# A change to a kernel

A Trainium2 kernel in Tile. Each change is traced through the code before it is run; then its result is given, and at the end why.

## The inputs

From the reference program:

~~~python
kernel_name = 'mk_adj_resnorm_d2_adj_64_36567a'
def setup_inputs(seed: int = 0):
    np.random.seed(seed)
    _w = jnp.asarray
    def _rec_inputs():
        import jax
        import jax.numpy as jnp
        _gk = jax.random.key(seed)
        x = -0.0002928 + 1 * jax.random.normal(jax.random.fold_in(_gk, 1), (8, 2048, 64), jnp.float32)
        _w = (1.0 + jnp.arange(2048, dtype=jnp.float32)) ** -0.5
        _w = _w / _w.mean()
        _pij = jnp.clip(0.00390625 * _w[:, None] * _w[None, :], 0.0, 1.0)
        _a = jax.random.uniform(jax.random.fold_in(_gk, 2), (2048, 2048)) < _pij
        _a = jnp.logical_or(_a, jnp.swapaxes(_a, -1, -2))
        _a = jnp.logical_or(_a, jnp.eye(2048, dtype=bool))
        _af = _a.astype(jnp.float32)
        _af = _af / jnp.maximum(_af.sum(-1, keepdims=True), 1.0)
        adj = _af
        return x, adj
    x, adj = _rec_inputs()
    def _L0_gnn_setup():
        import jax, jax.numpy as jnp
        import numpy as np
        key = jax.random.key(seed)
        ks = jax.random.split(key, 5)
        B, N, IN, OUT, K, D = (32, 2048, 64, 64, 3, 16)
        x = jax.random.normal(ks[0], (B, N, IN), dtype=jnp.float32)
        A = jax.random.uniform(ks[1], (N, N), dtype=jnp.float32)
        A = A / jnp.sum(A, axis=-1, keepdims=True)
        embedding = jax.random.normal(ks[2], (N, D), dtype=jnp.float32) * 0.3
        weight = jax.random.normal(ks[3], (D, K, IN, OUT), dtype=jnp.float32) * 0.1
        bias = jax.random.normal(ks[4], (D, OUT), dtype=jnp.float32) * 0.1
        return {'x': x, 'A': A, 'embedding': embedding, 'weight': weight, 'bias': bias}
    _L0_gnn_all = _L0_gnn_setup()
    _L0_gnn_in = {k: v for k, v in _L0_gnn_all.items() if k in ('embedding', 'weight', 'bias', )}
    del _L0_gnn_all
    def _L1_gnn_setup():
        import jax, jax.numpy as jnp
        import numpy as np
        CHEB_K = 3
        EMBED_DIM = 16
        DIM_IN = 64
        DIM_OUT = 64
        key = jax.random.key(seed)
        k1, k2, k3, k4, k5 = jax.random.split(key, 5)
        B, N, C, D = (32, 2048, DIM_IN, EMBED_DIM)
        x = jax.random.normal(k1, (B, N, C), dtype=jnp.float32)
        node_embeddings = jax.random.normal(k2, (N, D), dtype=jnp.float32)
        lap = jax.random.normal(k3, (N, N), dtype=jnp.float32) / jnp.sqrt(jnp.float32(N))
        weights_pool = jax.random.normal(k4, (D, CHEB_K + 1, C, DIM_OUT), dtype=jnp.float32) * 0.05
        bias_pool = jax.random.normal(k5, (D, DIM_OUT), dtype=jnp.float32) * 0.05
        return {'x': x, 'node_embeddings': node_embeddings, 'lap': lap, 'weights_pool': weights_pool, 'bias_pool': bias_pool}
    _L1_gnn_all = _L1_gnn_setup()
    _L1_gnn_in = {k: v for k, v in _L1_gnn_all.items() if k in ('node_embeddings', 'weights_pool', 'bias_pool', )}
    del _L1_gnn_all
    return {
        "x": x,
        "adj": adj,
        "L0_gnn_embedding": _L0_gnn_in["embedding"],
        "L0_gnn_weight": _L0_gnn_in["weight"],
        "L0_gnn_bias": _L0_gnn_in["bias"],
        "L1_gnn_node_embeddings": _L1_gnn_in["node_embeddings"],
        "L1_gnn_weights_pool": _L1_gnn_in["weights_pool"],
        "L1_gnn_bias_pool": _L1_gnn_in["bias_pool"],
    }
~~~

## The kernel

This version passes the check below. Parts that the changes do not touch are left out, as marked.

~~~python
from contextlib import ExitStack
from itertools import islice
import concourse.bass as bass
import concourse.tile as tile
from concourse import mybir
from concourse.masks import make_identity
from concourse._compat import with_exitstack
F32 = mybir.dt.float32
F32R = mybir.dt.float32r
AF = mybir.ActivationFunctionType
ALU = mybir.AluOpType
AX = mybir.AxisListType
P = 128
N = 2048
B = 8
C = 64
D = 16
NJ = N // P
BC = B * C
NB = 256
NBLK = N // NB
SB = NB // P
BQ = BC // P
GROUPS = NB * B // P
LN_EPS = 1e-5
V0 = C // 2
V1 = C // 4
class Pinned:
    def __init__(self, tc, engine):
        self._tc, self._engine = tc, engine
    def __getattr__(self, name):
        f = getattr(self._engine, name)
        def call(*args, **kwargs):
            return self._tc.keep_in_program_order(f(*args, **kwargs))
        return call
@with_exitstack
def two_graph_layers(ctx: ExitStack, tc: tile.TileContext, x, x_t, adj_b, adj_q, layers, out):
    nc = tc.nc
    PSUM = bass.MemoryType.PSUM
    pe, dve, act, pool = (Pinned(tc, e) for e in (nc.tensor, nc.vector, nc.scalar, nc.gpsimd))
    sp = Pinned(tc, nc.sync)
    const = ctx.enter_context(tc.tile_pool(name="const", bufs=1))
    feat = ctx.enter_context(tc.tile_pool(name="feat", bufs=1))
    stream = ctx.enter_context(tc.tile_pool(name="stream", bufs=4))
    wgt = ctx.enter_context(tc.tile_pool(name="wgt", bufs=1))
    two = ctx.enter_context(tc.tile_pool(name="two", bufs=2))
    one = ctx.enter_context(tc.tile_pool(name="one", bufs=1))
    three = ctx.enter_context(tc.tile_pool(name="three", bufs=3))
    small = ctx.enter_context(tc.tile_pool(name="small", bufs=2))
    dram = ctx.enter_context(tc.tile_pool(name="dram", bufs=1, space=bass.MemoryType.DRAM))
    ps_acc = ctx.enter_context(tc.tile_pool(name="ps_acc", bufs=2, space=PSUM))
    ps_big = ctx.enter_context(tc.tile_pool(name="ps_big", bufs=3, space=PSUM))
    def heads(t):
        return t.rearrange("p (b c) -> p b c", b=B)
    def big(name):
        return ps_big.tile([P, 2, 512], F32, tag="big", name=name)
    def copy(i, dst, src):
        if i % 2:
            act.activation(dst, src, AF.Copy)
        else:
            dve.tensor_copy(dst, src)
    x_all = feat.tile([P, NJ, BC], F32, tag="x", name="x")
    X = [x_all[:, j, :] for j in range(NJ)]
    u_all = feat.tile([P, NJ, BC], F32, tag="u", name="u")
    U = [u_all[:, j, :] for j in range(NJ)]
    def halves(a, h, lo):
        dve.tensor_copy(h, a)
        dve.tensor_tensor(lo, a, h.bitcast(F32), op=ALU.subtract)
        return h.bitcast(F32), lo.bitcast(F32)
    def units(x):
        return x.rearrange("p j x -> p (j x)").rearrange("p (v x) -> p v x", v=8)
    raw_weights, written = {}, set()
    def load_weights(li, kk, c, room=None):
        part = slice(8 * c, 8 * c + 8)
        a = room[0] if room else one.tile([P, 8, P], F32, tag="sq", name="wraw")
        act.dma_start(out=a, in_=layers[li][1][kk][:, part, :])
        third = None
        if kk == 0:
            third = room[1] if room else three.tile([P, 8, C], F32, tag="f2k", name="wthird")
            act.dma_start(out=third, in_=layers[li][2][:, part, :])
        raw_weights[li, kk, c] = a, third
    for c, slabs in enumerate((range(13), range(13, NJ), (), ())):
        for j in slabs:
            act.dma_start(out=X[j], in_=x[j * P:(j + 1) * P, :])
        load_weights(0, 0, c, (units(u_all[:, 4 + 3 * c:6 + 3 * c, :]), units(u_all[:, 6 + 3 * c:7 + 3 * c, :])))
    raw = []
    for li, (emb_t, _, _, bias) in enumerate(layers):
        e = two.tile([P, NB], F32, tag="acc", name="eraw")
        pool.dma_start(out=e, in_=emb_t.rearrange("d (c n) -> (d c) n", c=NBLK))
        b = three.tile([D, C], F32, tag="f2k", name="braw")
        pool.dma_start(out=b, in_=bias)
        raw.append((e, b))
    idle = one.tile([P, P], F32, tag="wsplit", name="idle")
    dve.memset(idle, 0.0)
    ps = big("pi")
    for _ in range(7):
        pe.matmul(ps[:, 0, 0:P], idle, idle, start=True, stop=True)
    ident = const.tile([P, P], F32, tag="ident", name="ident")
    make_identity(nc, ident)
    w_room = wgt.tile([P, NB * C], F32, tag="w", name="w")
    eps = const.tile([P, 1], F32, tag="eps", name="eps")
    nc.vector.memset(eps, LN_EPS)
    mask = const.tile([P, 4], F32, tag="mask", name="mask")
    e2 = [const.tile([P, NB], F32R, tag=f"e2{i}", name=f"e2{i}") for i in range(2)]
    e25 = const.tile([P, NB], F32R, tag="e25", name="e25")
    bst = [const.tile([P, C], F32R, tag=f"bst{i}", name=f"bst{i}") for i in range(2)]
    s1 = const.tile([P, N], F32R, tag="s1", name="s1")
    for t in (*bst, s1):
        nc.gpsimd.memset(t.bitcast(F32), 0.0)
    cst = const.tile([P, NJ], F32, tag="cst", name="cst")
    inv = const.tile([P, NJ, 2], F32, tag="inv", name="inv")
    estk = []
    for li, (e, b) in enumerate(raw):
        hl = three.tile([P, 8, P], F32R, tag="wst", name="hl")
        eh = halves(e, hl[:, 0:2, :].rearrange("p a n -> p (a n)"), hl[:, 2:4, :].rearrange("p a n -> p (a n)"))
        hb = three.tile([D, 2, C], F32R, tag="f2k", name="hb")
        bh = halves(b, hb[:, 0, :], hb[:, 1, :])
        ed = dram.tile([4 * D, N], F32, tag=f"ed{li}", name=f"ed{li}")
        for q in range(4):
            pool.dma_start(out=ed[q * D:(q + 1) * D, :].rearrange("d (c n) -> (d c) n", c=NBLK), in_=eh[q % 2])
            pool.dma_start(out=bst[li][q * D:(q + 1) * D, :].bitcast(F32), in_=bh[q // 2])
        estk.append(ed)
    dve.tensor_reduce(mask, ident.rearrange("p (q n b) -> p n q b", q=4, n=4), AX.XY, ALU.add)
    wd = {k: [dram.tile([P, 8, P], F32, tag=f"wd{k}{c}", name=f"wd{k[0]}{k[1]}{c}") for c in range(v // 8)]
          for k, v in {(0, 0): V0, (0, 1): V1, (1, 0): V0, (1, 1): V0}.items()}
    def split_weights(part, li, kk, c, room=None):
        if part == 0:
# ... lines 128 to 133 left out
            s = room() if room else one.tile([P, 8, P], F32R, tag="row", name="wsplit")
            dve.tensor_copy(s, a)
            raw_weights[li, kk, c] = a, s
            return
        a, s = raw_weights[li, kk, c]
        r = 32 if part == 1 else 96
        dve.tensor_tensor(s[r:r + 32, :, :], a[r:r + 32, :, :], s[r:r + 32, :, :].bitcast(F32), op=ALU.subtract)
        if part == 2:
            if (li, kk) == (0, 0):
                wst.ready.append(s)
            else:
                store_weights(li, kk, c)
    def store_weights(li, kk, c):
        pool.dma_start(out=wd[li, kk][c], in_=raw_weights[li, kk, c][1].bitcast(F32))
        written.add(((li, kk), c))
    bxd = {(li, j): dram.tile([NB * B, C], F32, tag=f"bx{li}{j}", name=f"bx{li}{j}")
           for li in range(2) for j in range(NBLK)}
    pd = {(li, j): dram.tile([P, GROUPS * C], F32, tag=f"pd{li}{j}", name=f"pd{li}{j}")
          for li in range(2) for j in range(NBLK)}
    x1d = [dram.tile([NB * B, C], F32, tag=f"x1d{j}", name=f"x1d{j}") for j in range(NBLK)]
    sd = [dram.tile([4, P, NJ // 2, P], F32, tag=f"sd{j}", name=f"sd{j}") for j in range(NBLK)]
    ud = [dram.tile([P, SB, BC], F32, tag=f"ud{j}", name=f"ud{j}") for j in range(NBLK)]
    zd = [dram.tile([C, NB, B], F32, tag=f"zd{j}", name=f"zd{j}") for j in range(NBLK)]
    cd = [dram.tile([2, SB, P], F32, tag=f"cd{j}", name=f"cd{j}") for j in range(NBLK)]
    def load_u(blocks):
        for j in blocks:
            sp.dma_start(out=u_all[:, 2 * j:2 * j + 2, :], in_=ud[j])
    def rows_of(t):
        return t.rearrange("(s p) o -> p s o", p=P)
    def load_s1():
        for q in range(4):
            pool.dma_start(out=s1[q * D:(q + 1) * D, :].bitcast(F32), in_=estk[1][(q // 2) * D:(q // 2 + 1) * D, :])
    plain = {("A0", 0), ("A0", 1), ("B0", 0), ("A1", 0), ("Z1", 0)}
    factors = {1: (("quarter", (0, 0)), "A11", "B11"), 2: (("quarter", (0, 1)), "A12", "B21"), 3: (("sum", 3), "A12", "B22"),
               4: (("quarter", (1, 1)), "A22", "T4"), 5: (("sum", 0), "A21", "T1"), 6: (("sum", 1), "A22", "T2"),
               7: (("sum", 2), "A11", "T3")}
    orders = {("V1", 0): (1, 2, 3, 4, 7, 6, 5), ("V1", NBLK - 1): (1, 4, 7, 6, 5, 2, 3)}
    usual = (1, 4, 7, 2, 6, 5, 3)
    class Ahead:
        def __init__(self, bufs, new, load, order, written=None):
            self.bufs, self.new, self.load, self.written = bufs, new, load, written
            self.order, self.ready, self.held = list(order), [], 0
        def fill(self):
            while (len(self.ready) + self.held < self.bufs and self.order
                   and (self.written is None or self.order[0] in self.written)):
                t = self.new()
                self.load(t, self.order.pop(0))
                self.ready.append(t)
        def next(self):
            self.fill()
            return self.ready.pop(0)
    def load_adj(t, key):
        kind, j, i = key
        src = {"plain": lambda: adj_b[j][:, 4 * i:4 * i + 4, :], "quarter": lambda: adj_q[j][i],
               "sum": lambda: sd[j][i]}[kind]()
        if key == ("plain", 0, 0):
            for m in range(4):
                sp.dma_start(out=t[:, m * NB:(m + 1) * NB], in_=src[:, m, :])
        else:
            sp.dma_start(out=t, in_=src.rearrange("p k n -> p (k n)"))
    quarters = [("quarter", at) for at in ((0, 0), (1, 1), (1, 0), (0, 1))]
    adj = Ahead(4, lambda: stream.tile([P, 4 * NB], F32, tag="a", name="a"), load_adj,
                [key for phase in ("A0", "B0", "A1") for j in range(NBLK)
                 for key in ([("plain", j, i) for i in range(NJ // 4)] if (phase, j) in plain
                             else [(kind, j, i) for kind, i in (quarters if phase == "A0" else
                                                           [factors[p][0] for p in usual])])])
    def load_last_phase():
        adj.order += [(kind, j, i) for j in range(NBLK) for kind, i in (factors[p][0] for p in orders.get(("V1", j), usual))]
        adj.fill()
    wst = Ahead(3, lambda: three.tile([P, 8, P], F32R, tag="wst", name="wst"),
                lambda t, kc: sp.dma_start(out=t.bitcast(F32), in_=wd[kc[0]][kc[1]]),
                [(k, c) for k in ((0, 0), (0, 1), (1, 0), (1, 1)) for _ in range(NBLK)
                 for c in range((V1 if k == (0, 1) else V0) // 8)], written)
    class Stage:
        def __init__(self, n, phase, j):
            self.n, self.phase, self.j = n, phase, j
            self.li, self.kk = int(phase[1]), int(phase[0] != "A")
            self.half = phase == "B0"
            self.plain = (phase, j) in plain
            self.wide = phase == "Z1" and j >= 2
            self.narrow = phase == "Z1" and j == 1
            self.length = 64 if self.plain else 56
            self.units = C // 2 if self.half else C
            self.e2 = e2[n % 2]
            self.t = self.sq = None
            self.dev = {}
        def load_e(self):
            cols = slice(self.j * NB, (self.j + 1) * NB)
            if self.narrow:
                self.e2 = e25
            for h in range(2):
                pool.dma_start(out=self.e2[64 * h:64 * h + 64, :].bitcast(F32), in_=estk[self.li][:, cols])
            if self.phase == "Z1":
                self.c = (one.tile([P, 2, NB], F32, tag="wraw", name="c") if self.j == 2
                          else two.tile([P, 2, NB], F32, tag="c", name="c"))
                pool.dma_start(out=self.c, in_=cd[self.j].rearrange("k s p -> k (s p)").partition_broadcast(P))
        def load_acc(self):
            self.acc = two.tile([P, GROUPS, C], F32, tag="acc", name="acc")
            if self.kk == 0:
                pool.dma_start(out=self.acc, in_=rows_of(bxd[self.li, self.j]))
            else:
                pool.dma_start(out=self.acc, in_=pd[self.li, self.j].rearrange("p (s o) -> p s o", o=C))
        def features(self):
            if self.t is None:
                self.t = two.tile([P, NB, B], F32, tag="t", name="t")
            return self.t
        def load_xt(self):
            t = self.features()
            pool.dma_start(out=t[0:C, :, :], in_=x_t[:, self.j * NB:(self.j + 1) * NB, :])
        def bias(self):
            ps = big("pb")
            for s in range(SB):
                pe.matmul(ps[:, s, 0:C], self.e2[:, s * P:(s + 1) * P], bst[self.li], start=True, stop=True)
            for s in range(SB):
                j = SB * self.j + s
                bx = three.tile([P, BC], F32, tag="f2k", name="bx")
                dve.tensor_tensor(heads(bx), heads(X[j]), ps[:, s, None, 0:C].to_broadcast([P, B, C]), op=ALU.add)
                rows = bxd[self.li, self.j].rearrange("(n b) o -> n b o", b=B)[s * P:(s + 1) * P]
                pool.dma_start(out=rows, in_=heads(bx))
        def weights(self, g0, g1):
            if g0 == 0:
                self.w = w_room[:, 0:NB * self.units].rearrange("p (n o) -> p n o", n=NB)
            made = []
            for g in range(g0, g1):
                if g % 4 == 0:
                    self.ws = wst.next()
                ps = big("pw").rearrange("p h (v n) -> p h v n", n=NB)
                for i in range(2):
                    for h in range(2):
                        r = slice(64 * h, 64 * h + 64)
                        pe.matmul(ps[:, h, i, :], self.ws[r, 2 * (g % 4) + i, :], self.e2[r, :],
                                  start=True, stop=True)
                made.append(ps)
            if g1 == self.units // 4:
                wst.fill()
            for g, ps in zip(range(g0, g1), made):
                dst = self.w[:, :, 4 * g:4 * g + 4].rearrange("p n (v h) -> p n v h", h=2)
                copy(0 if self.n and g % (8 if self.phase == "A0" else 3) == (2 if self.phase == "A0" else 1) else 1, dst, ps.rearrange("p h v n -> p n v h"))
        def apply(self, c):
            ps = big("po")
            s0 = 4 * c
            t = self.t.rearrange("p n b -> p (n b)")
            for s in range(4):
                for q in range(4):
                    n0 = (s0 + s) * 16 + 4 * q
                    rows, nodes = slice(n0 * B, n0 * B + 32), slice(n0, n0 + 4)
                    if self.half:
                        for h in range(2):
                            r = slice(64 * h, 64 * h + 64)
                            pe.matmul(ps[32 * q:32 * q + 32, h, s * P:(s + 1) * P], t[r, rows],
                                      self.w[r, nodes, :].rearrange("p n o -> p (n o)"), start=True, stop=True)
                    else:
                        psv = ps.rearrange("p a (s x) -> p (a s) x", s=2)
                        pe.matmul(psv[32 * q:32 * q + 32, s, :], t[:, rows],
                                  self.w[:, nodes, :].rearrange("p n o -> p (n o)"), start=True, stop=True)
            acc = self.acc[:, s0:s0 + 4, :]
            for i in range(4):
                if self.half:
                    for h in range(2):
                        dst = acc[:, :, 32 * h:32 * h + 32]
                        src = ps[:, h, :].rearrange("p (s n o) -> p s n o", s=4, n=4)[:, :, i, :]
                        dve.scalar_tensor_tensor(dst, src, mask[:, i:i + 1], dst, op0=ALU.mult, op1=ALU.add)
                else:
                    src = ps.rearrange("p a (s n o) -> p (a s) n o", s=2, n=4)[:, :, i, :]
                    dve.scalar_tensor_tensor(acc, src, mask[:, i:i + 1], acc, op0=ALU.mult, op1=ALU.add)
        def post(self, part, s0=0, s1=GROUPS):
            a = self.acc[:, s0:s1, :]
            flat = a.rearrange("p s o -> p (s o)")
            g = s1 - s0
            if self.kk == 0:
                if part == 0:
                    pool.dma_start(out=pd[self.li, self.j], in_=flat)
                return
            if part == 0:
                mean = small.tile([P, GROUPS], F32, tag="mean", name="mean")[:, 0:g]
# ... lines 309 to 311 left out
                if self.sq is None:
                    self.sq = one.tile([P, GROUPS, C], F32, tag="sq", name="sq")
                act.activation(self.sq[:, s0:s1, :].rearrange("p s o -> p (s o)"), flat, AF.Square)
            elif part == 1:
                dev = small.tile([P, GROUPS], F32, tag="dev", name="dev")[:, 0:g]
                dve.tensor_reduce(dev, self.sq[:, s0:s1, :], AX.X, ALU.add)
                act.activation(dev, dev, AF.Sqrt, bias=eps, scale=1.0 / C)
                self.dev[s0] = dev
            else:
                rstd = small.tile([P, GROUPS], F32, tag="rstd", name="rstd")[:, 0:g]
                dve.reciprocal(rstd, self.dev[s0])
                dve.tensor_tensor(a, a, rstd[:, :, None].to_broadcast([P, g, C]), op=ALU.mult)
                if self.li == 1:
                    rows = slice(self.j * NB * B + s0 * P, self.j * NB * B + s1 * P)
                    (pool if s1 - s0 == GROUPS else sp).dma_start(out=rows_of(out[rows, :]), in_=a)
                    return
                pool.dma_start(out=rows_of(x1d[self.j][s0 * P:s1 * P, :]), in_=a)
        def load_x(self, slabs):
            nodes = x1d[self.j].rearrange("(n b) o -> n (b o)", b=B)
            for s in slabs:
                pool.dma_start(out=X[SB * self.j + s], in_=nodes[s * P:(s + 1) * P, :])
        def turn(self, k, feature=None):
            slabs = X[SB * self.j:SB * self.j + SB] if feature == "x" else self.slabs
            order = list(range(SB) if feature == "x" or self.phase == "A0" else reversed(range(SB)))
            ps = big("pt")
            psv = ps.rearrange("p a (q n) -> p (a q) n", n=P)
            for s in order:
                for q in range(BQ):
                    pe.transpose(psv[:, s * BQ + q, :], slabs[s][:, q * P:(q + 1) * P], ident)
            t = self.features()
            for s in order:
                for par in range(2):
                    src = psv[64 * par:64 * par + 64, s * BQ:(s + 1) * BQ, :]
                    copy(s, t[64 * k:64 * k + 64, s * P:(s + 1) * P, par::2], src.rearrange("p q n -> p n q"))
        def product(self):
            if self.wide:
                if self.j % 2 == 0:
                    self.rest = self.pair[1].rest = self.strassen(X)
                    return islice(self.rest, self.length)
                return self.rest
            if self.narrow:
                return self.strassen(X)
            if self.phase == "Z1":
                return self.turned(X, self.softmax())
            if self.kk:
                return self.turned(U, self.loaded()) if self.plain else self.strassen(U)
            if self.n == 0 or (self.phase, self.j) == ("A0", NBLK - 1):
                self.slabs = U[SB * self.j:SB * self.j + SB]
            else:
                made = one.tile([P, SB, BC], F32, tag="wraw", name="u")
                self.slabs = [made[:, s, :] for s in range(SB)]
            return self.straight(X) if self.plain else self.strassen(X)
        def softmax(self):
            for p in range(8):
                yield [self.p[p][:, i, :] for i in range(2)]
        def loaded(self):
            for _ in range(NJ // 4):
                self.a = a = adj.next().rearrange("p (m n) -> p m n", n=NB)
                yield [a[:, i, :] for i in range(4)]
        def accumulator(self, name):
            return ps_acc.tile([P, BC], F32, tag="acc", name=name)
        def straight(self, right):
            accs = [self.accumulator("pu") for _ in range(SB)]
            for m0 in range(0, NJ, 4):
                self.a = adj.next().rearrange("p (m n) -> p m n", n=NB)
                pairs = [(s, m) for s in range(SB) for m in range(m0, m0 + 4)]
                if self.n == 0 and m0 < NJ - 4:
                    pairs.sort(key=lambda at: at[1])
                for s, m in pairs:
                    pe.matmul(accs[s], self.a[:, m - m0, s * P:(s + 1) * P], right[m],
                              start=(m == 0), stop=(m == NJ - 1))
                    yield 2
                    if m == NJ - 1:
                        copy(s if self.n else 1, self.slabs[s], accs[s])
            self.store_u()
        def store_u(self):
            if self.kk == 0 and self.slabs[0] is not U[-SB]:
                for s in range(SB):
                    (sp if self.li else pool).dma_start(out=ud[self.j][:, s, :], in_=self.slabs[s])
        def strassen(self, right):
            half = BC // 2
            k_slab = NJ // 2
            sums = self.sums
            rights = {"B11": lambda k: right[2 * k][:, 0:half], "B21": lambda k: right[2 * k + 1][:, 0:half],
                      "B22": lambda k: right[2 * k + 1][:, half:BC]}
            for i in range(4):
                rights[f"T{i + 1}"] = lambda k, i=i: sums[i](k)
            order = orders.get((self.phase, self.j), usual)
            if self.wide:
                temps = [three.tile([P, BC], F32, tag="f2k", name="temp") for _ in range(3)]
                mine = {f"A{h + 1}{t + 1}": self.pair[h].quarters[t] for h in range(2) for t in range(2)}
            else:
                room = one.tile([P, 4, half], F32, tag="wsplit", name="temps")
                temps = [room[:, i, :] for i in range(4)]
                mine = {f"A{h + 1}{t + 1}": self.halves[h, t] for h in range(2) for t in range(2)} if self.narrow else {}
            nodes = NB if self.wide else P
            streamed = self.phase == "A0"
            inside = streamed or self.wide or self.narrow
            def quarter(name):
                if streamed:
                    mine[name] = adj.next()
                    adj.held += 1
            def sum_of_a(i, name, a, b, op):
                dve.tensor_tensor(mine[name], mine[a], mine[b], op=op)
                if streamed:
                    pool.dma_start(out=sd[self.j][i].rearrange("p k n -> p (k n)"), in_=mine[name])
            def times(p):
                _, left, what = factors[p]
                acc = self.accumulator(f"p{p}")[:, 0:2 * nodes]
                a = (mine[left] if inside else adj.next()).rearrange("p (k n) -> p k n", n=nodes)
                for k in range(k_slab):
                    start, stop = k == 0, k == k_slab - 1
                    if self.kk:
                        for q in range(2):
                            pe.matmul(acc[:, q * nodes:(q + 1) * nodes], rights[what](k)[:, q * P:(q + 1) * P],
                                      a[:, k, :], start=(start and q == 0), stop=(stop and q == 1))
                            yield nodes / NB
                    else:
                        pe.matmul(acc, a[:, k, :], rights[what](k), start=start, stop=stop)
                        yield 1
                return acc
            def add(dst, a, b, op=ALU.add):
                if not isinstance(dst, tuple):
                    dve.tensor_tensor(dst, a, b, op=op)
# ... lines 436 to 496 left out
        def used(self, what):
            first = {"T4": 0, "T1": 4, "T2": 8, "T3": 12}.get(what)
            if (self.phase, self.j) in (("A0", NBLK - 1), ("Z1", NBLK - 2)) and first is not None:
                load_u(range(first // 2, min(first // 2 + 2, NBLK - 1 + self.li)))
        def repeat(self, s):
            if self.wide:
                self.pair[s].store_z()
            if self.narrow and s == 0:
                self.store_z()
            if self.half:
                t = self.t[:, s * P:(s + 1) * P, :]
                if self.j == NBLK - 1:
                    act.copy(t[64:128, :, :], t[0:64, :, :])
                else:
                    pool.dma_start(out=t[64:128, :, :], in_=t[0:64, :, :])
        def turned(self, stationary, moving):
            accs = [self.accumulator("pz").rearrange("p (q n) -> p q n", n=NB) for _ in range(2)]
            m0 = 0
# ... lines 515 to 527 left out
            for s in range(SB):
                self.repeat(s)
        def turned_half(self, i, acc):
            t = self.features()
            for par in range(2):
                r = slice(64 * par, 64 * par + 64)
                src = acc[r, :, :].rearrange("p q n -> p n q")
                at = slice(par + 4 * i, par + 4 * i + 3, 2)
                if self.phase == "Z1":
                    dve.tensor_tensor(t[64:128, :, at], src, self.c[r, 1, :, None].to_broadcast([64, NB, 2]),
                                      op=ALU.mult)
                else:
                    copy(par, t[0:64, :, at], src)
        def store_z(self):
            pool.dma_start(out=zd[self.j], in_=self.t[64:128, :, :])
        def load_z(self):
            pool.dma_start(out=self.features()[64:128, :, :], in_=zd[self.j])
        def sums_of_a(self, c):
            q = self.a.rearrange("p (k t) (s n) -> p t s k n", t=2, s=2)
            r = one.tile([P, 4, 2, P], F32, tag="sq", name="sums")
            dve.tensor_tensor(r[:, 0], q[:, 0, 1], q[:, 1, 1], op=ALU.add)
            dve.tensor_tensor(r[:, 1], r[:, 0], q[:, 0, 0], op=ALU.subtract)
            dve.tensor_tensor(r[:, 2], q[:, 0, 0], q[:, 0, 1], op=ALU.subtract)
            dve.tensor_tensor(r[:, 3], q[:, 1, 0], r[:, 1], op=ALU.subtract)
            sp.dma_start(out=sd[self.j][:, :, 2 * c:2 * c + 2, :].rearrange("i p k n -> p i k n"), in_=r)
        def scores(self, c):
            ps = big("ps")
            for i in range(2):
                m = 2 * c + i
                pe.matmul(ps[:, 0, i * NB:(i + 1) * NB], s1[:, m * P:(m + 1) * P], self.e2,
                          start=True, stop=True)
            p = three.tile([P, 2, NB], F32, tag="f2k", name="p")
            dve.scalar_tensor_tensor(p, ps[:, 0, :].rearrange("p (m n) -> p m n", m=2), 0.0,
                                     self.c[:, 0, None, :].to_broadcast([P, 2, NB]),
                                     op0=ALU.max, op1=ALU.subtract)
            act.activation(p.rearrange("p m n -> p (m n)"), p.rearrange("p m n -> p (m n)"), AF.Exp)
            self.p[c] = p
# ... lines 565 to 582 left out
        def take_halves(self):
            self.halves = {(h, t): stream.tile([P, 4 * NB], F32, tag="a", name="p") for h in range(2) for t in range(2)}
        def normalize(self, t):
            if self.narrow:
                for h in range(2):
                    p = self.halves[h, t].rearrange("p (m n) -> p m n", n=P)
                    dve.tensor_tensor(p, p, self.c[:, 1, None, h * P:h * P + P].to_broadcast([P, NJ // 2, P]),
                                      op=ALU.mult)
                return
            p = self.quarters[t].rearrange("p (m n) -> p m n", n=NB)
            dve.tensor_tensor(p, p, self.c[:, 1, None, :].to_broadcast([P, NJ // 2, NB]), op=ALU.mult)
        def scores_of_rows(self, s, h):
            ps = big("pr")
            for i in range(2):
                at = (2 * h + i) * 512
                pe.matmul(ps[:, i, :], self.e2[:, s * P:(s + 1) * P], s1[:, at:at + 512],
                          start=True, stop=True)
            if h == 0:
                self.top = small.tile([P, 2], F32, tag="top", name="top")
                self.r = [one.tile([P, 1024], F32, tag=tag, name=tag) for tag in ("sq", "row")]
            dve.tensor_scalar(self.r[h], ps.rearrange("p a x -> p (a x)"), 0.0, 0.0, op0=ALU.max, op1=ALU.max,
                              accum_out=self.top[:, h:h + 1])
        def statistics(self, s):
            j = SB * self.j + s
            dve.tensor_tensor(cst[:, j:j + 1], self.top[:, 0:1], self.top[:, 1:2], op=ALU.max)
            low = small.tile([P, 1], F32, tag="low", name="low")
            dve.tensor_scalar(low, cst[:, j:j + 1], -1.0, None, op0=ALU.mult)
            for h, r in enumerate(self.r):
                act.activation(r, r, AF.Exp, bias=low, accum_out=inv[:, j, h:h + 1])
        def store_c(self):
            mine = slice(SB * self.j, SB * self.j + SB)
            dve.tensor_tensor(inv[:, mine, 0], inv[:, mine, 0], inv[:, mine, 1], op=ALU.add)
            dve.reciprocal(inv[:, mine, 0], inv[:, mine, 0])
            for k, a in enumerate((cst, inv[:, :, 0])):
                pool.dma_start(out=cd[self.j][k].rearrange("s p -> p s"), in_=a[:, mine])
    HB = BC // 2
    class Sums:
        def __init__(self, slabs, rooms):
            q = slabs.rearrange("p (k t) (c x) -> p t c k x", t=2, c=2)
            self.b11, self.b12, self.b21, self.b22 = q[:, 0, 0], q[:, 0, 1], q[:, 1, 0], q[:, 1, 1]
            self.t = [self.b12 if r is None else r for r in rooms]
        def make(self, i, k0=0, k1=NJ // 2):
            cut = lambda a: a[:, k0:k1, :]
            t, b11, b12, b21, b22 = ([cut(a) for a in self.t], *map(cut, (self.b11, self.b12, self.b21, self.b22)))
            if i == 0:
                dve.tensor_tensor(t[0], b12, b11, op=ALU.subtract)
            elif i == 1:
                dve.tensor_tensor(t[1], b22, t[0], op=ALU.subtract)
            elif i == 2:
                dve.tensor_tensor(t[2], b22, b12, op=ALU.subtract)
            else:
                dve.tensor_tensor(t[3], b22, t[0], op=ALU.subtract)
                dve.tensor_tensor(t[3], t[3], b21, op=ALU.subtract)
        def __getitem__(self, i):
            return lambda k: self.t[i][:, k, :]
    def thirds(a, n):
        return [a[:, i * 2048:(i + 1) * 2048].rearrange("p (k x) -> p k x", x=HB) for i in range(n)]
    flat_x, flat_u = (a.rearrange("p j x -> p (j x)") for a in (x_all, u_all))
    sums = {}
    for phase, slabs, room, n in (("B0", u_all, w_room[:, 10240:16384], 3), ("A1", x_all, flat_u, 4),
                                  ("V1", u_all, flat_x, 3)):
        r = thirds(room, n)
        sums[phase] = Sums(slabs, [r[1], r[2], r[3], r[0]] if n == 4 else [r[0], None, r[1], r[2]])
    sums["A0"] = sums["Z1"] = sums["A1"]
    stages = [Stage(8 * i + j, phase, j) for i, phase in enumerate(("A0", "B0", "A1", "Z1", "V1"))
              for j in range(NBLK)]
    for st in stages:
        st.sums = sums.get(st.phase)
# ... lines 651 to 656 left out
    split_rooms = [lambda: one.tile([P, 8, P], F32R, tag="wsplit", name="wsplit"),
                   lambda: one.tile([P, 8, P], F32R, tag="wraw", name="wsplit"),
                   lambda: one.tile([P, 8, P], F32R, tag="row", name="wsplit"),
                   lambda: two.tile([P, 8, P], F32R, tag="acc", name="wsplit")]
    wst.order = wst.order[4:]
    plans = [{} for _ in stages]
    def put(n, i, f, *args):
        plans[n].setdefault(i * stages[n].length / 64, []).append((f, args))
    def spread(n, first, last, jobs):
        for i, job in enumerate(jobs):
            put(n, first + (last - first) * i / max(len(jobs) - 1, 1), *job)
    for c, (n, places) in enumerate(((0, (40, 42, 44)), (0, (50, 52, 54)), (0, (58, 60, 62)), (1, (2, 4, 6)))):
        for part, place in enumerate(places):
            put(n, place, split_weights, part, 0, 0, c, split_rooms[c])
    for c in range(V0 // 8):
        put(1, 8 + 6 * c, store_weights, 0, 0, c)
    put(4, 48, load_s1)
    later = [(0, 1, c) for c in range(V1 // 8)] + [(1, 0, c) for c in range(V0 // 8)]
    for n, key in enumerate(later):
        put(2 + n, 4, load_weights, *key)
        for part in range(3):
            put(2 + n, 24 + 5 * part, split_weights, part, *key)
    for c in range(V0 // 8):
        put(26 + c, 10, load_weights, 1, 1, c)
        for part in range(3):
            put(26 + c, 40 + part, split_weights, part, 1, 1, c)
    for i, (n, place) in ((0, (8, 51)), (3, (8, 54)), (2, (9, 1)), (1, (9, 10))):
        put(n, place, sums["B0"].make, i)
    for i, place in enumerate((16, 24, 30, 52)):
        put(1, place, sums["A0"].make, i)
    for i, place in ((0, 20), (3, 24), (2, 32)):
        put(16, place, sums["A1"].make, i, 0, 7)
        put(16, 50, sums["A1"].make, i, 7, 8)
    put(17, 10, sums["A1"].make, 1)
    for i, place in ((0, 2), (3, 6), (2, 16), (1, 26)):
        put(32, place, sums["V1"].make, i)
    for n, st in enumerate(stages):
        phase = st.phase
        cuts = (0, 3, 6, 9, 12, 14, 16) if st.units == C else (0, 3, 6, 8)
        if phase == "V1" and st.j:
            put(n, 4, st.weights, 0, 1)
            cuts = (1, 4, 7, 10, 13, 16)
        weights = [(st.weights, *g) for g in zip(cuts, cuts[1:])]
        bursts = None
        if phase == "A0":
            for c in range(NJ // 4 if st.j == 1 else 0):
                put(n, 16 * c + 10, st.sums_of_a, c)
            spread(n + 1, 1, 31, weights)
            turned, bursts, posts = 33, (38, 38, 38, 38), (50,)
        elif phase == "B0":
            for c in range(NJ // 4 if st.j == 0 else 0):
                put(n, (10, 26, 36, 57)[c], st.sums_of_a, c)
            if st.j == 7:
                spread(n, 35, 54, weights)
                bursts, posts = (0, 0, 6, 10), ()
                put(n + 1, 16, st.load_x, range(SB))
                for k in range(6):
                    put(n + 1, (11 if k < 3 else 12.5) + 0.5 * k, st.post, k % 3, 8 - k // 3 * 8, 16 - k // 3 * 8)
            else:
                spread(n + 1, 3, 13, weights)
                bursts, posts = (19, 19, 29, 29), (38, 46.5, 50)
                put(n + 2, 5, st.load_x, range(SB))
        elif phase == "A1":
            spread(n + 1, 12, 34.5, weights)
            turned, bursts, posts = 4, (43, 43, 43, 43), (56,)
            for s, h, place in ((0, 0, 38), (0, 1, 40), (1, 0, 57), (1, 1, 60)):
                put(*((n, place) if st.j or s == 0 else (n + 1, place - 43)), st.scores_of_rows, s, h)
            put(n, 41, st.statistics, 0)
            put(*((n, 62) if st.j else (n + 1, 19)), st.statistics, 1)
            put(n + 1, 24, st.store_c)
        elif phase == "V1":
            spread(n, (22 if 0 < st.j < 7 else 12 if st.j else 4), (62 if st.j < 7 else 42), weights)
            bursts, posts = (4, 4, 4, 4), (15, 19, 23)
            put(n, 20, st.load_z)
        if bursts and n + 1 < len(stages):
            if phase[0] == "A":
                put(n + 1, turned, st.turn, 1)
            for i, place in enumerate(bursts):
                put(n + 1, place, st.apply, i if phase == "A0" else i ^ 2)
            for k, place in enumerate(posts):
                put(n + 1, place, st.post, k)
        if n + 1 < len(stages):
            if n < 24 or n > 30:
                put(n, 44 if n < 23 else 37 if n < 24 else 4, stages[n + 1].load_e)
        if phase[0] == "A":
            put(n, 48 if n == 0 else 36 if st.li == 0 else 38.5, st.bias)
            if st.li == 0:
                put(max(n, 1), 20 if n else 4, st.load_xt)
            else:
                put(n, 47 if st.j else 57, st.turn, 0, "x")
        if phase != "Z1":
            put(*((1, 26) if n == 0 else (n, 54) if st.kk == 0 else (n, 30)), st.load_acc)
        elif st.narrow:
            put(24, 1, st.take_halves)
            put(23, 48, st.load_e)
            for t, places in enumerate(((3, 5, 37), (7, 10, 40))):
                for i, place in enumerate(places):
                    put(24, place, *((st.numerators, t, i) if i < 2 else (st.normalize, t)))
            put(26, 10, load_last_phase)
        elif st.wide:
            first, even, odd = (n - 2, (16, 24, 32), (40, 48, 56)) if n % 2 == 0 else (n - 2, (28, 36, 44), (4, 12, 20))
            load = ((25, 40) if n == 28 else (n - 3, 4)) if n % 2 == 0 else (n - 3, 10)
            if n == 26:
                first, even, odd, load = 25, (4, 12, 18), (22, 30, 36), (24, 40)
            elif n == 27:
                first, even, odd, load = 25, (66, 69, 72), (44, 52, 58), (25, 8)
            put(*load, st.load_e)
            for t, places in enumerate((even, odd)):
                for i, place in enumerate(places):
                    at = (first, place) if place < 64 else (first + 1, place - 64)
                    put(*at, *((st.numerators, t, i) if i < 2 else (st.normalize, t)))
        else:
            st.p = [None] * 8
# ... lines 770 to 775 left out
    for c in (2, 3):
        put(len(stages) - 1, 50, last.apply, c)
    put(len(stages) - 1, 58, last.post, 0, 8, 16)
    for n, st in enumerate(stages):
        done = 0
        todo = sorted(plans[n])
        def catch_up():
            while todo and todo[0] <= done:
                for f, args in plans[n][todo.pop(0)]:
                    f(*args)
        catch_up()
# ... lines 787 to 795 left out
    last.apply(1)
    for part, g0, g1 in ((0, 4, 8), (1, 0, 4), (2, 0, 4), (1, 4, 8), (2, 4, 8)):
        last.post(part, g0, g1)
def kernel(x, adj, L0_gnn_embedding, L0_gnn_weight, L0_gnn_bias,
           L1_gnn_node_embeddings, L1_gnn_weights_pool, L1_gnn_bias_pool):
# ... lines 801 to 803 left out
    def laid(a, shape, order, flat):
        return np.ascontiguousarray(np.asarray(a).reshape(shape).transpose(order)).reshape(flat)
    def four_times(a):
        return np.ascontiguousarray(np.repeat(a[:, None], 4, axis=1)).reshape(P, *a.shape[2:])
    arrays = {
        "x": laid(x, (B, N, C), (1, 0, 2), (N, BC)),
        "x_t": laid(x, (B, N, C), (2, 1, 0), (C, N, B)),
        "adj_q": laid(adj, (NBLK, SB, P, NJ // 2, 2, P), (0, 1, 4, 5, 3, 2), (NBLK, SB, 2, P, NJ // 2, P)),
# ... lines 812 to 826 left out
    ap = {name: nc.dram_tensor(f"in_{name}", a.shape, mybir.dt.from_np(a.dtype), kind="ExternalInput").ap()
          for name, a in arrays.items()}
    out = nc.dram_tensor("out", (N * B, C), F32, kind="ExternalOutput").ap()
# ... lines 830 to 836 left out
~~~

## The check

Each version is built for the chip and then run in the instruction-level simulator with its race detector on. The run must end, and the outputs must be finite and agree with the reference within bounds. A version can fail by a data race, a semaphore race, a deadlock, NaN or inf, wrong values, a read of memory that it has not written, or a refusal by the build. The simulator fills memory that was never written with NaN and refuses most reads of bytes that still belong to an earlier tile. Tile gives a tile its slot at its first write; tiles of one tag take their slots in the order in which the code first writes them, while other ready work may be reordered; a deadlock over slots is found when the kernel is built.

## Change 1, to the kernel above

~~~diff
--- before.py
+++ after.py
@@ -48,8 +48,11 @@
     three = ctx.enter_context(tc.tile_pool(name="three", bufs=3))
     small = ctx.enter_context(tc.tile_pool(name="small", bufs=2))
     dram = ctx.enter_context(tc.tile_pool(name="dram", bufs=1, space=bass.MemoryType.DRAM))
-    ps_acc = ctx.enter_context(tc.tile_pool(name="ps_acc", bufs=2, space=PSUM))
+    ps_acc = ctx.enter_context(tc.tile_pool(name="ps_acc", bufs=1, space=PSUM))
     ps_big = ctx.enter_context(tc.tile_pool(name="ps_big", bufs=3, space=PSUM))
+    in_use = [0]
+    def acc_bank(i):
+        return ps_acc.tile([P, BC], F32, tag=f"acc{in_use[0] ^ i}", name="pa")
     def heads(t):
         return t.rearrange("p (b c) -> p b c", b=B)
     def big(name):
@@ -179,8 +182,9 @@
                 t = self.new()
                 self.load(t, self.order.pop(0))
                 self.ready.append(t)
-        def next(self):
-            self.fill()
+        def next(self, fill=True):
+            if fill or not self.ready:
+                self.fill()
             return self.ready.pop(0)
     def load_adj(t, key):
         kind, j, i = key
@@ -250,25 +254,33 @@
                 dve.tensor_tensor(heads(bx), heads(X[j]), ps[:, s, None, 0:C].to_broadcast([P, B, C]), op=ALU.add)
                 rows = bxd[self.li, self.j].rearrange("(n b) o -> n b o", b=B)[s * P:(s + 1) * P]
                 pool.dma_start(out=rows, in_=heads(bx))
-        def weights(self, g0, g1):
-            if g0 == 0:
+        def weights(self, v0, v1):
+            if v0 == 0:
                 self.w = w_room[:, 0:NB * self.units].rearrange("p (n o) -> p n o", n=NB)
-            made = []
-            for g in range(g0, g1):
-                if g % 4 == 0:
-                    self.ws = wst.next()
-                ps = big("pw").rearrange("p h (v n) -> p h v n", n=NB)
-                for i in range(2):
-                    for h in range(2):
-                        r = slice(64 * h, 64 * h + 64)
-                        pe.matmul(ps[:, h, i, :], self.ws[r, 2 * (g % 4) + i, :], self.e2[r, :],
-                                  start=True, stop=True)
-                made.append(ps)
-            if g1 == self.units // 4:
-                wst.fill()
-            for g, ps in zip(range(g0, g1), made):
-                dst = self.w[:, :, 4 * g:4 * g + 4].rearrange("p n (v h) -> p n v h", h=2)
-                copy(0 if self.n and g % (8 if self.phase == "A0" else 3) == (2 if self.phase == "A0" else 1) else 1, dst, ps.rearrange("p h v n -> p n v h"))
+                self.ws = {}
+            for c in range(v0 // 8, (v1 - 1) // 8 + 1):
+                if c not in self.ws:
+                    self.ws[c] = wst.next(fill=False)
+            pairs = list(range(v0, v1))
+            made = [(v, big("pw").rearrange("p h (v n) -> p h v n", n=NB)) for v in pairs[:-1:2]]
+            spare = []
+            if len(pairs) % 2:
+                spare = [pairs.pop()]
+                made.append((spare[0], acc_bank(1).rearrange("p (h v n) -> p h v n", h=2, n=NB)))
+            for at in zip(spare + pairs, pairs + spare):
+                for h, v in enumerate(at):
+                    r = slice(64 * h, 64 * h + 64)
+                    i, ps = (v - v0) % 2, made[(v - v0) // 2][1]
+                    pe.matmul(ps[:, h, i, :], self.ws[v // 8][r, v % 8, :], self.e2[r, :], start=True, stop=True)
+            wst.held = 1 if v1 % 8 else 0
+            wst.fill()
+            if spare:
+                made.insert(1, made.pop())
+            for k, (v, ps) in enumerate(made):
+                m = 1 if v in spare else 2
+                dst = self.w[:, :, 2 * v:2 * v + 2 * m].rearrange("p n (v h) -> p n v h", h=2)
+                on_dve = k == len(made) // 2 and v not in spare and self.n and (v > 16 if self.phase == "A0" else self.phase != "V1" or v0)
+                copy(0 if on_dve else 1, dst, ps.rearrange("p h v n -> p n v h"))
         def apply(self, c):
             ps = big("po")
             s0 = 4 * c
@@ -369,7 +381,8 @@
                 self.a = a = adj.next().rearrange("p (m n) -> p m n", n=NB)
                 yield [a[:, i, :] for i in range(4)]
         def accumulator(self, name):
-            return ps_acc.tile([P, BC], F32, tag="acc", name=name)
+            in_use[0] ^= 1
+            return acc_bank(0)
         def straight(self, right):
             accs = [self.accumulator("pu") for _ in range(SB)]
             for m0 in range(0, NJ, 4):
@@ -692,17 +705,22 @@
         put(32, place, sums["V1"].make, i)
     for n, st in enumerate(stages):
         phase = st.phase
-        cuts = (0, 3, 6, 9, 12, 14, 16) if st.units == C else (0, 3, 6, 8)
-        if phase == "V1" and st.j:
-            put(n, 4, st.weights, 0, 1)
-            cuts = (1, 4, 7, 10, 13, 16)
+        sevens = phase == "V1" or n in (*range(1, 7), *range(16, 23))
+        cuts = (0, 6, 12, 16) if st.half else (0, 4, 11, 18, 25, 32) if sevens else (0, 6, 12, 18, 24, 28, 32)
         weights = [(st.weights, *g) for g in zip(cuts, cuts[1:])]
+        def place_weights(n, places):
+            for place, job in zip(places, weights):
+                put(n, place, *job)
         bursts = None
         if phase == "A0":
             for c in range(NJ // 4 if st.j == 1 else 0):
                 put(n, 16 * c + 10, st.sums_of_a, c)
-            spread(n + 1, 1, 31, weights)
-            turned, bursts, posts = 33, (38, 38, 38, 38), (50,)
+            if sevens:
+                place_weights(n + 1, (1, 5, 14, 23, 32))
+                turned, bursts, posts = 34.5, (39.5, 39.5, 39.5, 39.5), (51,)
+            else:
+                spread(n + 1, 1, 31, weights)
+                turned, bursts, posts = 33, (38, 38, 38, 38), (50,)
         elif phase == "B0":
             for c in range(NJ // 4 if st.j == 0 else 0):
                 put(n, (10, 26, 36, 57)[c], st.sums_of_a, c)
@@ -717,7 +735,10 @@
                 bursts, posts = (19, 19, 29, 29), (38, 46.5, 50)
                 put(n + 2, 5, st.load_x, range(SB))
         elif phase == "A1":
-            spread(n + 1, 12, 34.5, weights)
+            if sevens:
+                place_weights(n + 1, (1, 6, 14, 23.2, 32.3))
+            else:
+                spread(n + 1, 12, 34.5, weights)
             turned, bursts, posts = 4, (43, 43, 43, 43), (56,)
             for s, h, place in ((0, 0, 38), (0, 1, 40), (1, 0, 57), (1, 1, 60)):
                 put(*((n, place) if st.j or s == 0 else (n + 1, place - 43)), st.scores_of_rows, s, h)
@@ -725,7 +746,7 @@
             put(*((n, 62) if st.j else (n + 1, 19)), st.statistics, 1)
             put(n + 1, 24, st.store_c)
         elif phase == "V1":
-            spread(n, (22 if 0 < st.j < 7 else 12 if st.j else 4), (62 if st.j < 7 else 42), weights)
+            place_weights(n, (4, *((14, 23.2, 32.3, 41.5) if st.j in (0, 7) else (23.2, 32.3, 41.5, 50.7))))
             bursts, posts = (4, 4, 4, 4), (15, 19, 23)
             put(n, 20, st.load_z)
         if bursts and n + 1 < len(stages):
@@ -749,7 +770,7 @@
         elif st.narrow:
             put(24, 1, st.take_halves)
             put(23, 48, st.load_e)
-            for t, places in enumerate(((3, 5, 37), (7, 10, 40))):
+            for t, places in enumerate(((3, 7, 22), (37, 39.5, 57))):
                 for i, place in enumerate(places):
                     put(24, place, *((st.numerators, t, i) if i < 2 else (st.normalize, t)))
             put(26, 10, load_last_phase)
~~~

### Trace

1. The hunks in order.
- `ps_acc` goes to `bufs=1`; `acc_bank(i)` makes a `[128, 512]` fp32 tile (one bank) under tag `acc0` or `acc1`, chosen by `in_use[0] ^ i`.
- `Ahead.next` gains `fill=True`; touches the `wst` ring (pool `three`, 3 slots).
- `weights(v0, v1)` counts in pairs `v` instead of groups `g`; an odd last pair goes into `acc_bank(1)`; `wst.held` is set; new matmul order, copies and engine choice.
- `accumulator` toggles `in_use` and returns `acc_bank(0)`.
- `cuts` doubled, or the new `sevens` cuts (0, 4, 11, 18, 25, 32); `place_weights`.
- A0, A1, V1 places of `weights`, `turn`, `apply`, `post`.
- Narrow stage: new places of `numerators` and `normalize` in stage 24.

2. PSUM space. Two tags of one bank each, plus `big` 3 × 2 banks: 8 banks, equal to the 8 the Trainium skill gives in "PSUM — Partial Sum Buffer". It fits.

3. Even cuts, `weights(0, 6)`: `pairs[:-1:2]` = 0, 2, 4, three `big` tiles. `zip(pairs, pairs)` gives (v, v), so h = 0 and 1 of each v land in `ps[:, h, i, :]`, i = (v − v0) % 2. Row tile 0 writes bank 0 and row tile 64 writes bank 1 of the tile, as separate banks. `dst` has 4 columns against `ps` `[P, 256, 2, 2]`. Old group g covered pairs 2g, 2g+1 and `ws[r, 2*(g%4)+i]`, which equals `ws[v//8][r, v%8]`. Values agree.

4. Odd cut, `weights(4, 11)`: pairs 4..10; `pairs[:-1:2]` = 4, 6, 8; `spare = [10]`; `made[3]` is the spare tile, rearranged `p (h v n)` with h = 2, n = 256, so v = 1. The zip of [10,4,5,6,7,8,9] with [4,5,6,7,8,9,10] gives (10,4), (4,5), (5,6), (6,7), (7,8), (8,9), (9,10). Each v gets h = 0 once and h = 1 once. For v = 10: i = 0, `made[6 // 2]`, in range. The copy for the spare has m = 1, `dst` `[P, 256, 1, 2]`, source `[P, 256, 1, 2]`. Indices and shapes close. Cuts (11,18), (18,25), (25,32) have the same form with spare 17, 24, 31.

5. Does the spare bank meet a row-tile conflict? Both halves of the spare live in one bank: h = 0 writes columns 0..255 from row tile 0 (`r = slice(0, 64)`), h = 1 writes columns 256..511 from row tile 64, on all 128 partitions. The same PSUM page of the Trainium skill says different row tiles may not access one bank at the same time, that software must synchronise them, and that such a pair raises the collision error. In issue order the first is matmul 1 of 14 and the second is matmul 14. Between them stand row tile 0 matmuls for v = 4..9 and row tile 64 matmuls for v = 4..9, into banks of the three `big` tiles. No instruction of another engine reads or writes the spare bank between the two, so no semaphore stands between them by data flow. The question is whether distance in the queue orders them.

6. The Trainium skill, "TensorE: Matmul & The Clock Gate", states that matmuls start and end in program order, and that matmuls on different row groups run concurrently with starts a few ns apart. Program order of completion therefore does not show that matmul 1 has finished when matmul 14 starts; only resource use does. Six further matmuls on row tile 0 follow matmul 1, and six on row tile 64 precede matmul 14. Each row tile streams 256 columns per matmul; matmul 14 has to follow matmul 12 on its own rows, and matmul 12 starts after matmul 11, which follows matmul 1 by five matmuls on row tile 0. Matmul 1 is long complete in that chain. The rotation of the zip exists to give this spacing. How many intervening matmuls the race detector accepts, the Trainium skill does not say. On the hardware order the pair is separated.

7. Written-bits: both spare matmuls use `start=True, stop=True`. The second clears bits of the bank, not data, and nothing accumulates. Columns 0..255 keep their values for the copy.

8. Slots of `acc0`/`acc1`. `acc_bank(1)` takes the tag opposite to the current accumulator and does not toggle. In `times`, product p holds tag t; the spare takes t^1, whose last tile is product p−1. A deadlock needs a reader of product p−1 that is traced after the spare's matmuls and waits on later PE work. The consuming `add` calls are in lines left out and are not guessed at. From the printed places: `put` scales by 56/64, each product yields 8 units. Places 14, 23, 32 give 12.25, 20.1, 28.0; 23.2, 32.3, 41.5, 50.7 give 20.3, 28.3, 36.3, 44.4; place 5 gives 4.4 and place 6 gives 5.25. All fall mid-product, about 4 units in, in products 1 to 6 of a stage. `usual` gained no change. The next `accumulator` call takes t^1 after the spare's copy, which is traced inside `weights`. The ring of two in the old code had the same alternation, so product p+1 needs product p−1 released; the spare moves that need forward by half a product. Reads traced at the boundary between products precede it.

9. Are both banks ever live at a spare? `straight` and `turned` hold two accumulators; these run in plain stages 0, 1, 8, 16, 24. `sevens` for n = 1..6 places into stages 2..7, n = 16..22 into 17..23, V1 into 32..39: all `strassen`, neither wide nor narrow. Stage n = 23 places into 24 with even cuts, n = 0 and 7 likewise; half stages use (0, 6, 12, 16), all even. No spare is taken while `accs` holds both tags. V1 place 4 runs `weights(0, 4)`, even.

10. Ring `wst`, 3 slots. `weights(0,4)`: pops c = 0, `held` = 1, fill to ready 2: three live. `weights(4,11)`: pops c = 1, matmuls finish c = 0, `held` = 1, ready 1, one load into the slot of c = 0, whose readers are already traced. `weights(25,32)`: pops c = 3 earlier at (18,25), `held` = 0, fill to 3 after the last reader is traced. Even cut (6,12) uses c = 0, 1; (12,18) c = 1, 2; (18,24) ends `held` = 0. If `ready` is empty at `next`, `fill` loads up to 3 − held, at most three live with the held one. The `written` gate is unchanged. Closed by `wst.held = 1 if v1 % 8 else 0`.

11. `w_room` order. A0: last weights at 32, `turn` 34.5, `apply` 39.5, `post` 51. A1: last at 32.3, `apply` 43. V1: `weights(0,4)` of stage n is put at place 4 after the previous stage's `apply` calls were appended to the same key, so the reads precede the overwrite; the last stage finishes at 41.5 before `last.apply` at 50.

12. Narrow stage. t = 0 at 3, 7, 22; t = 1 at 37, 39.5, 57, all in stage 24, before stage 25 uses `halves`. `take_halves` at 1 and `load_e` at (23, 48) precede. `weights` of stage 23 spans 12..34.5 and holds all three `big` tiles only within one call. `numerators` is left out; its scratch cannot be traced.

13. Weighing. Shapes, indices, `wst` and accumulator tags close on printed lines. The riskiest new access is the pair of row-tile writes into the one spare bank, a possible bank conflict; it is closed by `zip(spare + pairs, pairs + spare)`, which puts twelve matmuls between them. Second comes a slot deadlock on the spare tag, which the mid-product places avoid. No fault is certain; a pass is expected, with a race report as the main alternative.

Verdict before the run: it passes the check (chance of passing: 62 in 100).

### Result

The version failed with a data race.

~~~text
PsumBankConflict: PSUM bank conflict (core 0): PE WRITE(pa_682) and the earlier PE WRITE(pa_682) both use PSUM bank 1, partitions 0-31, and nothing orders them: the earlier instruction is PE instruction #225 and engine PE is only synchronized with PE instructions through #220. PSUM collision: two Tensor Engine matmuls from different row tiles (stationary operands at SBUF partitions 0 and 64, tiling mode 64x128) write the same PSUM bank quadrant (partitions 0-127 and 0-127) without ordering. The PE array runs different row tiles of one tiling mode concurrently; on trn2 this is NRT error 1004 (PSUM_COLLISION) at 4 or more fp32 columns per matmul and silently wrong sums at 1-2 columns.
Prior Instruction I-683 :  PE Matmult wait:S[Activation_49]>=21 out=[dt.float32@pa_682_set:[[512, 128], [1, 256]]] in=[dt.float32r@e21_141_set:[[256, 64], [1, 256]], dt.float32r@wst_455_set+256:[[1024, 64], [1, 128]]] start_tensor_calc=True stop_tensor_calc=True tile_size=(64, 128) tile_position=(0, 0) 
Current Instruction I-696 :  PE Matmult out=[dt.float32@pa_682_set+256:[[512, 128], [1, 256]]] in=[dt.float32r@e21_141_set+16384:[[256, 64], [1, 256]], dt.float32r@wst_455_set+65792:[[1024, 64], [1, 128]]] start_tensor_calc=True stop_tensor_calc=True tile_size=(64, 128) tile_position=(64, 0)  update:S[PE_49]+=5
~~~

## Trying a fix

Step 5 named it; steps 6 and 13 dismissed it: I-683 and I-696 write columns 0 and 256 of pa_682 from row tiles 0 and 64, with PE synchronized only through #220, before #225. Distance is no order; an ACT copy of the first half between them supplies one.

~~~diff
--- before.py
+++ after.py
@@ -273,8 +273,10 @@
                     i, ps = (v - v0) % 2, made[(v - v0) // 2][1]
                     pe.matmul(ps[:, h, i, :], self.ws[v // 8][r, v % 8, :], self.e2[r, :], start=True, stop=True)
+                    if v in spare:
+                        copy(1, self.w[:, :, 2 * v + h], ps[:, h, 0, :])
             wst.held = 1 if v1 % 8 else 0
             wst.fill()
             if spare:
-                made.insert(1, made.pop())
+                made.pop()
             for k, (v, ps) in enumerate(made):
                 m = 1 if v in spare else 2
~~~

ACT reads the spare's first half after its matmul, and the last matmul must wait for that read, since Tile serializes two engines on one bank. The two row tiles are thereby ordered through ACT. Each half goes to column 2v+h, as before; `made.pop()` drops the second copy and keeps the DVE choice. No space is added. Remaining risk: a later fault hidden so far, such as the moved narrow places or a left-out line. Chance of passing: 82 in 100.

The patched version passed the check.

The pass bears out that a ScalarE read between the two halves gives the missing order; the patched version was not run on a chip. Columns 0 and 256, named above, are where the two writes start: I-683 writes columns 0 to 255, and I-696 writes columns 256 to 511. This cures the fault: the h = 1 matmul of the spare pair now waits for a copy that itself waits for the h = 0 matmul. It gives up the single copy of the spare and puts a ScalarE wait into the PE stream. The printed code shows no second bank shared in this way.

## Why change 1 failed

The Trainium skill, "PSUM — Partial Sum Buffer", gives the rule: different row tiles cannot access one bank at the same time, and software must synchronise them. Before the change, `big` is `[P, 2, 512]` and `ps[:, h, i, :]` gives each row tile its own bank. Whether a chip would collide with twelve matmuls in between is not settled; the page describes the collision for accesses at the same time.

The trace in hindsight. Step 5 noted "no semaphore stands between them". Step 6 then closed the pair wrongly: "Matmul 1 is long complete in that chain" and "On the hardware order the pair is separated." It took a later matmul's start on a row tile as proof that an earlier one has finished writing PSUM. The TensorE page states program order of start and end, and also that one matmul's drain overlaps the next one's fill. Step 13 still called the risk "closed by `zip(spare + pairs, pairs + spare)`" and ranked the race report as the alternative. The rule quoted in step 5 demands synchronisation, and the loop of change 1 has none. The counts (14 matmuls, twelve between) hold. The slot deadlock ranked second did not occur: the patched version passed with the same tags and places.

To carry over. When a change puts matmuls from different row tiles of one tiling mode into one quadrant of a PSUM bank, look for a wait that ties the second to the completion of the first; spacing them apart in the PE queue is not synchronisation.
